# A change to a kernel

A Trainium2 kernel in Tile for eight cores. Each change is traced through the code before it is run; then its result is given, and at the end why.

## The inputs

From the reference program:

~~~python
kernel_name = 'mk_macaron_d2_jaxref_r8_b801ec'
~~~

The reference program's inputs, by name, type and shape, before any split over the cores:

~~~text
L0_attn_x: bfloat16 [1, 1024, 256]
L0_attn_Wq: bfloat16 [256, 256]
L0_attn_Wk: bfloat16 [64, 256]
L0_attn_Wv: bfloat16 [64, 256]
L0_attn_Wo: bfloat16 [256, 256]
L0_ffn_w_gate: bfloat16 [256, 8]
L0_ffn_w1: bfloat16 [8, 256, 512]
L0_ffn_w3: bfloat16 [8, 256, 512]
L0_ffn_w2: bfloat16 [8, 512, 256]
L1_attn_in_proj_w: bfloat16 [10272, 256]
L1_attn_conv_w: bfloat16 [6144, 1, 4]
L1_attn_conv_b: bfloat16 [6144]
L1_attn_dt_bias: bfloat16 [32]
L1_attn_A_log: bfloat16 [32]
L1_attn_D: bfloat16 [32]
L1_attn_norm_w: bfloat16 [4096]
L1_attn_out_proj_w: bfloat16 [256, 4096]
L1_ffn_w_gate: bfloat16 [256, 1024]
L1_ffn_w_up: bfloat16 [256, 1024]
L1_ffn_w_down: bfloat16 [1024, 256]
~~~

## The kernel

This version passes the check below. Parts that the changes do not touch are left out, as marked.

~~~python
import numpy as np
import ml_dtypes
import concourse.bass as bass
from concourse import mybir
F32 = mybir.dt.float32
BF = mybir.dt.bfloat16
I32 = mybir.dt.int32
AF = mybir.ActivationFunctionType
OP = mybir.AluOpType
AX = mybir.AxisListType
ET = mybir.EngineType
GROUPS = [list(range(8))]
def input_shard_spec():
    return {}
def _tables():
    half = 4
    inv = 1.0 / (10000.0 ** (np.arange(half, dtype=np.float32) / np.float32(half)))
    ang = np.arange(1024, dtype=np.float32)[:, None] * inv[None, :].astype(np.float32)
    c, s = np.cos(ang), np.sin(ang)
    cs = np.concatenate([c, c, -s, s], axis=1).astype(np.float32)
    cs = np.concatenate([cs, cs * np.float32(8.0 ** -0.5)], axis=1)
    cs = cs.reshape(2, 8, 64, 32).transpose(1, 0, 2, 3).reshape(8, 128, 32)
# ... lines 23 to 27 left out
        slots = [2 * ((r + q) % 4) + b for q in range(4) for b in range(2)]
# ... lines 29 to 34 left out
def kernel(tc, ins, outs):
    nc = tc.nc
    V, S, PE, GP, SY = nc.vector, nc.scalar, nc.tensor, nc.gpsimd, nc.sync
# ... lines 38 to 45 left out
    cp = es.enter_context(tc.tile_pool(name="const", bufs=1))
    wp = es.enter_context(tc.tile_pool(name="work", bufs=2))
    def T(shape, dt, name):
        return cp.tile(list(shape), dt, name=name)
    ms, eps = ExitStack(), ExitStack()
    mop = ms.enter_context(tc.tile_pool(name="moew", bufs=1))
    ep = eps.enter_context(tc.tile_pool(name="ep", bufs=1))
    xall = ep.tile([128, 4, 256], BF, name="xall")
# ... lines 54 to 62 left out
    w1 = [mop.tile([128, 2, 512], BF, name=f"w1_{e}") for e in range(8)]
    w3 = [mop.tile([128, 2, 512], BF, name=f"w3_{e}") for e in range(8)]
    w2 = [mop.tile([128, 4, 256], BF, name=f"w2_{e}") for e in range(8)]
# ... lines 66 to 68 left out
    def load_slot(ws, wv, e):
        SY.dma_start(out=ws[e][:], in_=wv[bass.ds((pid + e // 2) % 4, 1), e % 2].rearrange("a p k i -> (a p) k i"))
# ... lines 71 to 84 left out
    wq_n = mop.tile([128, 2, 256], BF, name="wq_n")
    SY.dma_start(out=wq_n[:], in_=ins["L0_attn_Wq"].rearrange("(o p) e -> p o e", p=128))
    wkv_n = mop.tile([128, 256], BF, name="wkv_n")
    SY.dma_start(out=wkv_n[0:64, :], in_=ins["L0_attn_Wk"][:, :])
    SY.dma_start(out=wkv_n[64:128, :], in_=ins["L0_attn_Wv"][:, :])
    wo_n = mop.tile([128, 2, 256], BF, name="wo_n")
# ... lines 91 to 106 left out
    def hold(tile, till):
        GP.tensor_copy(out=tile, in_=till)
    def load_mid(till):
        for ws, wv in ((w1, w1v), (w3, w3v), (w2, w2v)):
            for e in (6, 7):
                hold(ws[e][0:1, 0, 0:1], till)
        for e in (6, 7):
            load_slot(w1, w1v, e)
            load_slot(w3, w3v, e)
            load_slot(w2, w2v, e)
# ... lines 117 to 148 left out
    wgx = ep.tile([128, 2, 8, 8], F32, name="wgx")
# ... lines 150 to 155 left out
    GP.memset(nhalf[:], -0.5)
    junk = T([128, 512], BF, "junk")
    GP.memset(junk[:], 0.0)
    def warm(n, psp, name, pin=True, **kw):
        w = psp.tile([128, 512], F32, name=name, **kw)
        for _ in range(n):
            i = PE.matmul(w[:], lhsT=junk[:, 0:128], rhs=junk[:], start=True, stop=True)
            if pin:
                tc.keep_in_program_order(i)
    def layernorm(x, tag):
        st = wp.tile([128, 6], F32, name=f"st_{tag}", tag="st")
        mv = wp.tile([128, 2], F32, name=f"mv_{tag}", tag="mv")
        ve = wp.tile([128, 1], F32, name=f"ve_{tag}", tag="ve")
        r = wp.tile([128, 1], F32, name=f"rs_{tag}", tag="rstd")
        V.bn_stats(out=st[:], in_=x)
        V.bn_aggr(out=mv[:], in_=st[:])
        V.tensor_scalar(out=ve[:], in0=mv[:, 1:2], scalar1=1e-5, scalar2=None, op0=OP.add)
        GP.tensor_tensor(out=r[:], in0=ve[:], in1=nhalf[:], op=OP.pow)
        xn = wp.tile([128, 256], F32, name=f"xn_{tag}", tag="xn")
        V.tensor_scalar(out=xn[:], in0=x, scalar1=mv[:, 0:1], scalar2=r[:], op0=OP.subtract, op1=OP.mult)
        return xn
    def ln_T(x, psp, tag, want_f32=False, want_lo=False, fill=0, ftag="o"):
        if fill:
            warm(fill, psp, f"warm_{tag}", tag=ftag)
        xn = layernorm(x, tag)
        tp = psp.tile([128, 2, 128], F32, name=f"lnT_{tag}", tag="misc")
        for k in range(2):
            PE.transpose(tp[:, k, :], xn[:, k * 128:(k + 1) * 128], identf[:])
        xT = wp.tile([128, 2, 128], BF, name=f"xT_{tag}", tag="xT")
        V.tensor_copy(out=xT[:], in_=tp[:])
        if want_lo:
            xTl = wp.tile([128, 2, 128], BF, name=f"xTl_{tag}", tag="xTl")
# ... lines 188 to 191 left out
        xTf = wp.tile([128, 2, 128], F32, name=f"xTf_{tag}", tag="xTf")
        S.copy(out=xTf[:], in_=tp[:])
        return xT, xTf
    wqkvT = mop.tile([128, 2, 384], BF, name="wqkvT")
    woT = mop.tile([128, 2, 256], BF, name="woT")
    def prep_att(psw):
        for k in range(2):
            t = psw.tile([128, 3, 128], BF, name=f"wqk{k}", tag="misc")
            for o in range(2):
                PE.transpose(t[:, o, :], wq_n[:, o, k * 128:(k + 1) * 128], identb[:])
            PE.transpose(t[:, 2, :], wkv_n[:, k * 128:(k + 1) * 128], identb[:])
            V.tensor_copy(out=wqkvT[:, k, :], in_=t[:].rearrange("p a b -> p (a b)"))
        t = psw.tile([128, 2, 2, 128], BF, name="wot", tag="misc")
        for k in range(2):
            for o in range(2):
                PE.transpose(t[:, k, o, :], wo_n[:, o, k * 128:(k + 1) * 128], identb[:])
        V.tensor_copy(out=woT[:], in_=t[:].rearrange("p k a b -> p k (a b)"))
    def moe(x_in, tag, extra=None):
        x_out = T([128, 256], F32, f"xmoe_{tag}")
        with tc.psum_pool(name=f"ps_moe{tag}", bufs=2, reuse_waits="tile") as psp:
            xT, xTf = ln_T(x_in, psp, f"moe{tag}", True, fill=6)
            lg = psp.tile([128, 8], F32, name=f"lg{tag}", tag="misc")
            for k in range(2):
                PE.matmul(lg[:], lhsT=xTf[:, k, :], rhs=wgf[:, k, :], start=k == 0, stop=k == 1)
            th = wp.tile([128, 8], F32, name=f"th{tag}", tag="r8a")
            S.activation(out=th[:], in_=lg[:], func=AF.Tanh, scale=1.0 / 30.0)
            nm = wp.tile([128, 1], F32, name=f"nm{tag}", tag="r1a")
            V.tensor_reduce(out=nm[:], in_=th[:], axis=AX.X, op=OP.max)
            V.tensor_scalar(out=nm[:], in0=nm[:], scalar1=-15.0, scalar2=None, op0=OP.mult)
            ex = wp.tile([128, 8], F32, name=f"ex{tag}", tag="r8b")
            sm = wp.tile([128, 1], F32, name=f"sm{tag}", tag="r1b")
            tt = wp.tile([128, 8], F32, name=f"tt{tag}", tag="r8e")
            S.activation(out=tt[:], in_=th[:], func=AF.Tanh, scale=15.0, bias=nm[:])
            dn = wp.tile([128, 8], F32, name=f"dn{tag}", tag="r8f")
# ... lines 226 to 229 left out
            gt = wp.tile([128, 8, 8], F32, name=f"gt{tag}", tag="r64a")
            eq = wp.tile([128, 8, 8], F32, name=f"eq{tag}", tag="r64b")
# ... lines 232 to 237 left out
            rk = wp.tile([128, 8], F32, name=f"rk{tag}", tag="r8c")
            V.tensor_reduce(out=rk[:], in_=gt[:], axis=AX.X, op=OP.add)
            ri = wp.tile([128, 1], F32, name=f"ri{tag}", tag="r1c")
            V.reciprocal(out=ri[:], in_=sm[:])
            V.tensor_scalar(out=rk[:], in0=rk[:], scalar1=1.5, scalar2=0.5, op0=OP.is_lt, op1=OP.mult)
            wt = wp.tile([128, 8], F32, name=f"wt{tag}", tag="r8d")
            V.scalar_tensor_tensor(out=wt[:], in0=ex[:], scalar=ri[:], in1=rk[:], op0=OP.mult, op1=OP.mult)
            for e in range(8):
                h1 = psp.tile([128, 4, 128], F32, name=f"h1_{tag}{e}", tag="h1")
                h3 = psp.tile([128, 4, 128], F32, name=f"h3_{tag}{e}", tag="h3")
# ... lines 248 to 252 left out
                sg = wp.tile([128, 4, 128], F32, name=f"sg{tag}{e}", tag="sg")
                S.activation(out=sg[:], in_=h1[:], func=AF.Silu)
                hT = wp.tile([128, 4, 128], BF, name=f"hT{tag}{e}", tag="hT")
# ... lines 256 to 258 left out
                o = psp.tile([128, 256], F32, name=f"o{tag}{e}", tag="o")
                for m in range(4):
                    PE.matmul(o[:], lhsT=hT[:, m, :], rhs=w2[e][:, m, :], start=m == 0, stop=m == 3)
                V.scalar_tensor_tensor(out=x_out[:], in0=o[:], scalar=wt[:, e:e + 1],
                                       in1=x_in if e == 0 else x_out[:], op0=OP.mult, op1=OP.add)
        return x_out
# ... lines 265 to 290 left out
    def prep_mamba():
        def win(m0):
            def go(psw):
                t = psw.tile([128, 2, 2, 128], BF, name=f"wint{m0}", tag="misc")
                for k in range(2):
                    for m in range(2):
                        PE.transpose(t[:, k, m, :], win_n[:, m0 + m, k * 128:(k + 1) * 128], identb[:])
                S.copy(out=winT[:, :, m0:m0 + 2, :], in_=t[:])
            return go
        def wdt(psw):
            t = psw.tile([128, 2, 4], BF, name="wdtt", tag="misc")
            for k in range(2):
                PE.transpose(t[:, k, :], wdt_n[:, k * 128:(k + 1) * 128], identb[0:4, 0:4])
            S.copy(out=wdtT[:], in_=t[:])
        def wout(i):
            def go(psw):
                t = psw.tile([128, 2, 128], BF, name=f"wout{i}", tag="misc")
                for o in range(2):
                    PE.transpose(t[:, o, :], wou_n[:, o, i, :], identb[:])
                S.activation(out=woutT[:, i, :], in_=t[:].rearrange("p a b -> p (a b)"), func=AF.Copy,
                             scale=nwf[:, i:i + 1])
            return go
# ... lines 313 to 320 left out
    def ffn(x_in, tag, dt=F32, extra=()):
        extra = list(extra)
        def more(n):
            for _ in range(min(n, len(extra))):
                extra.pop(0)(psp)
        x_out = T([128, 256], dt, f"xffn_{tag}")
        with tc.psum_pool(name=f"ps_ffn{tag}", bufs=2, reuse_waits="tile") as psp:
            xT, _ = ln_T(x_in, psp, f"ffn{tag}", fill=7)
            with tc.manual_schedule(engines={ET.PE, ET.DVE}):
                o = psp.tile([128, 256], F32, name=f"fo{tag}", tag="o")
                hl, Wl, al = [], [], []
                for b in range(2):
                    g = psp.tile([128, 4, 128], F32, name=f"fg{tag}{b}", tag="h1")
                    u = psp.tile([128, 4, 128], F32, name=f"fu{tag}{b}", tag="h3")
# ... lines 335 to 339 left out
                    sg = wp.tile([128, 4, 128], F32, name=f"fsg{tag}{b}", tag="sg")
                    S.activation(out=sg[:], in_=g[:], func=AF.Silu)
                    h = wp.tile([128, 4, 128], F32, name=f"fh{tag}{b}", tag="fh")
                    V.tensor_tensor(out=h[:], in0=sg[:], in1=u[:], op=OP.mult)
                    a = wp.tile([128, 4, 128], F32, name=f"fa{tag}{b}", tag="fa")
                    S.activation(out=a[:], in_=h[:], func=AF.Abs)
                    hl.append(h)
                    al.append(a)
                warm(3 if extra else 5, psp, f"warm2_{tag}", pin=False, tag="o")
                more(2)
                hs_l = []
                for b in range(2):
                    W = psp.tile([128, 4, 128], F32, name=f"fW{tag}{b}", tag="h1")
                    PE.matmul(W[:], lhsT=onesb[0:1, :], rhs=crow[:], start=True, stop=False, skip_group_check=True)
                    Wl.append(W)
                for b in range(2):
                    a, W = al[b], Wl[b]
                    gA = wp.tile([128, 3, 128], BF, name=f"fgA{tag}{b}", tag="fgA")
                    gB = wp.tile([128, 2, 128], BF, name=f"fgB{tag}{b}", tag="fgB")
                    gC = wp.tile([128, 128], BF, name=f"fgC{tag}{b}", tag="fgC")
# ... lines 360 to 369 left out
                for b in range(2):
                    hs = wp.tile([128, 4, 128], BF, name=f"fhs{tag}{b}", tag="fhs")
# ... lines 372 to 384 left out
    def moe_split():
        xn = ep.tile([128, 4, 256], F32, name="xn_e")
        xT = ep.tile([128, 2, 4, 128], BF, name="xT_e")
        xTl = ep.tile([128, 2, 4, 128], BF, name="xTl_e")
        with tc.psum_pool(name="ps_ep", bufs=2, reuse_waits="tile") as psp:
            warm(9, psp, "warm_e", pin=False, tag="o")
            tc.keep_in_program_order(S.preload_act_table_set("sqrt_and_others"))
            rs = []
            for g in range(2):
                st = ep.tile([128, 2, 6], F32, name=f"st_e{g}")
                mv = ep.tile([128, 2, 2], F32, name=f"mv_e{g}")
                r = ep.tile([128, 2], F32, name=f"rs_e{g}")
# ... lines 397 to 402 left out
            for g in range(2):
                mv, r = rs[g]
                V.reciprocal(out=r[:], in_=r[:])
                tp = psp.tile([128, 2, 2, 128], F32, name=f"tp_e{g}", tag="misc")
# ... lines 407 to 414 left out
            lg = psp.tile([128, 4, 8], F32, name="lg_e", tag="misc")
            th = ep.tile([128, 4, 8], F32, name="th_e")
            sgs = []
            def h1(e, m):
                h = psp.tile([128, 4, 128], F32, name=f"h1e{e}{m}", tag="h1")
                for g in range(2):
                    for k in range(2):
                        PE.matmul(h[:, 2 * g:2 * g + 2, :], lhsT=w1[e][:, k, m * 128:(m + 1) * 128],
                                  rhs=xT[:, k, 2 * g:2 * g + 2, :], start=k == 0, stop=k == 1)
                sg = ep.tile([128, 4, 128], BF, name=f"sge{e}{m}")
                S.activation(out=sg[:], in_=h[:], func=AF.Silu)
                sgs.append(sg)
# ... lines 427 to 435 left out
            nm = ep.tile([128, 4], F32, name="nm_e")
            V.tensor_reduce(out=nm[:], in_=th[:], axis=AX.X, op=OP.max)
            dz = ep.tile([128, 4, 8], F32, name="dz_e")
            V.tensor_tensor(out=dz[:], in0=th[:], in1=nm[:].unsqueeze(2).to_broadcast([128, 4, 8]), op=OP.subtract)
            tt = ep.tile([128, 4, 8], F32, name="tt_e")
            S.activation(out=tt[:], in_=dz[:], func=AF.Tanh, scale=15.0)
            gt = ep.tile([128, 4, 2, 8], F32, name="gt_e")
            eq = ep.tile([128, 4, 2, 8], F32, name="eq_e")
# ... lines 444 to 450 left out
            rk = ep.tile([128, 4, 2], F32, name="rk_e")
            V.tensor_reduce(out=rk[:], in_=gt[:], axis=AX.X, op=OP.add)
            V.tensor_scalar(out=rk[:], in0=rk[:], scalar1=1.5, scalar2=0.5, op0=OP.is_lt, op1=OP.mult)
            dn = ep.tile([128, 4, 8], F32, name="dn_e")
# ... lines 455 to 457 left out
            sm = ep.tile([128, 4], F32, name="sm_e")
# ... lines 459 to 461 left out
            wt = ep.tile([128, 4, 2], BF, name="wt_e")
            V.tensor_tensor(out=wt[:], in0=rk[:], in1=sm[:].unsqueeze(2).to_broadcast([128, 4, 2]), op=OP.mult)
            h1(0, 3)
            h1(1, 0)
# ... lines 466 to 468 left out
            for e in range(2):
                wb = psp.tile([128, 4, 128], F32, name=f"wb_e{e}", tag="misc")
                for i in range(4):
                    PE.matmul(wb[:, i, :], lhsT=wt[:, i, e:e + 1].to_broadcast([128, 128]), rhs=identb[:],
                              start=True, stop=True)
                wbs.append(ep.tile([128, 4, 128], BF, name=f"wbs_e{e}"))
                S.copy(out=wbs[e][:], in_=wb[:])
            h1(1, 3)
            sgw = [ep.tile([128, 4, 128], BF, name=f"sgw_e{m}") for m in range(4)]
# ... lines 478 to 480 left out
            xw1 = ep.tile([128, 2, 4, 128], BF, name="xw_e")
            xw = [xT, xw1]
            ot = [psp.tile([128, 512], F32, name=f"ot{eh}", tag="o") for eh in range(2)]
            hTs = {}
            def h3(n):
                e, m = divmod(n, 4)
                h = psp.tile([128, 4, 128], F32, name=f"h3e{n}", tag="h3")
                for k in range(2):
                    PE.matmul(h[:], lhsT=w3[e][:, k, m * 128:(m + 1) * 128], rhs=xw[e][:, k], start=k == 0, stop=k == 1)
                hT = hTs[n] = wp.tile([128, 4, 128], BF, name=f"hTe{n}", tag="hT")
                V.tensor_tensor(out=hT[:], in0=sgs[n][:], in1=h[:], op=OP.mult)
            def o(n):
                e, m = divmod(n, 4)
                for eh in range(2):
                    PE.matmul(ot[eh][:], lhsT=w2[e][:, m, eh * 128:(eh + 1) * 128],
                              rhs=hTs[n][:].rearrange("p a f -> p (a f)"), start=n == 0, stop=n == 7)
            h3(0)
            h3(1)
            V.tensor_tensor(out=xw1[:], in0=xT[:], in1=wbs[1][:].unsqueeze(1).to_broadcast([128, 2, 4, 128]), op=OP.mult)
            for n in range(8):
                o(n)
                if n < 6:
                    h3(n + 2)
            po = ep.tile([128, 8, 2, 64], BF, name="po_e")
            pr = ep.tile([128, 8, 2, 64], BF, name="pr_e")
            for eh in range(2):
                (S.copy if eh == 0 else V.tensor_copy)(out=po[:, :, eh, :],
                                                       in_=ot[eh][:].rearrange("p (s j) -> p s j", s=8))
            with tc.collective(replica_groups=GROUPS, shared_outs=[pr[:]], sems=1, stream="moe") as cc:
                (recv,) = cc.sems
                inc = cc.remote_dma_broadcast_einops(
                    pr[:].rearrange("p r k j -> p r (k j)"), po[:].rearrange("p s k j -> p s (k j)"),
                    remote_sem=recv, rearrange="R p S f -> S p R f")
                cc.wait_inc(recv, inc, acquire=[pr[:]])
            prep_att(psp)
            warm(3, psp, "warm_f", tag="h1")
            xo = psp.tile([128, 256], F32, name="xo_e", tag="h3")
            for hf in range(2):
                ps = slice(hf * 64, hf * 64 + 64)
                for k in range(2):
                    for R in range(4):
                        PE.matmul(xo[ps, k * 128:(k + 1) * 128], lhsT=pr[:, 4 * hf + R, k, :], rhs=identb[:],
                                  start=R == 0, stop=R == 3, tile_position=(0, hf * 64))
            V.tensor_tensor(out=x1[:], in0=xo[:], in1=xs[:], op=OP.add)
            order.__exit__(None, None, None)
            load_mid(pr[0:1, 0, 0, 0:1])
    moe_split()
    eps.close()
    x2 = T([128, 256], F32, "x2")
    k0m = mop.tile([128, 128], BF, name="k0m")
    kvm = mop.tile([128, 256], BF, name="kvm")
    k0a = mop.tile([128, 8, 128], BF, name="k0a")
    vka = mop.tile([128, 8, 256], BF, name="vka")
    keys = (k0a[:], vka[:, :, 128:256])
    kp = mop.tile([128, 8, 32], BF, name="kp")
    qp = mop.tile([128, 2, 4, 4, 32], BF, name="qp")
    GP.memset(kp[:], 0.0)
    GP.memset(kp[:, :, 24:25], -1.0)
    n40 = T([128, 1], F32, "n40")
    GP.memset(n40[:], -40.0)
    GP.memset(qp[:], 0.0)
    GP.memset(kvm[:, 0:128], 1.0)
    zerob = T([128, 128], BF, "zerob")
    GP.memset(zerob[:], 0.0)
    ones32 = T([128, 128], F32, "ones32")
    GP.memset(ones32[:], 1.0)
    qT = mop.tile([128, 2, 4, 128], BF, name="qT")
    gate_t = T([1, 1], BF, "gate_t")
    with tc.psum_pool(name="ps_qkv", bufs=1, reuse_waits="tile") as psp:
        tc.keep_in_program_order(S.preload_act_table_set("sqrt_and_others"))
        xT, xTl = ln_T(x1[:], psp, "att", want_lo=True, fill=7, ftag="warm")
        order = tc.manual_schedule(engines={ET.PE, ET.Activation, ET.DVE})
        order.__enter__()
        kv = psp.tile([128, 128], F32, name="kv")
        ktp = [psp.tile([128, 128], BF, name=f"ktp{s}", **({} if s else {"tag": "misc"})) for s in (1, 0)][::-1]
        qq = psp.tile([128, 256], F32, name="qq")
        for t, c in ((kv, slice(256, 384)), (qq, slice(0, 256))):
            for i, xx in enumerate((xT, xTl)):
                for k in range(2):
                    PE.matmul(t[:], lhsT=xx[:, k, :], rhs=wqkvT[:, k, c], start=i + k == 0, stop=i + k == 2)
        wb = psp.tile([128, 512], F32, name="warm_q", tag="warm")
        def fill(n):
            for _ in range(n):
                PE.matmul(wb[:], lhsT=junk[:, 0:128], rhs=junk[:], start=True, stop=True)
        rr = mop.tile([128, 40, 8], F32, name="rr")
        r2 = mop.tile([128, 40, 8], F32, name="r2")
        sq = mop.tile([128, 40, 8], F32, name="sq")
        nrm = T([128, 40], F32, "nrm")
        cq = T([128, 32], F32, "cq")
        kd = kv[:].rearrange("p (h d) -> p h d", d=8)
        qd = qq[:].rearrange("p (h d) -> p h d", d=8)
        def rope(src, lo, o, *between):
            n = src.shape[1]
            hi = lo + n
            V.tensor_tensor(out=rr[:, lo:hi, :], in0=src,
                            in1=cst[:, o:o + 8].unsqueeze(1).to_broadcast([128, n, 8]), op=OP.mult)
            V.tensor_tensor(out=r2[:, lo:hi, 0:4], in0=src[:, :, 4:8],
                            in1=cst[:, o + 8:o + 12].unsqueeze(1).to_broadcast([128, n, 4]), op=OP.mult)
            for f in between[:1]:
                f()
            V.tensor_tensor(out=r2[:, lo:hi, 4:8], in0=src[:, :, 0:4],
                            in1=cst[:, o + 12:o + 16].unsqueeze(1).to_broadcast([128, n, 4]), op=OP.mult)
            for f in between[1:]:
                f()
            V.tensor_tensor(out=rr[:, lo:hi, :], in0=rr[:, lo:hi, :], in1=r2[:, lo:hi, :], op=OP.add)
        def gather(dst, src, stream):
            with tc.collective(replica_groups=GROUPS, shared_outs=[dst[:]], sems=1, stream=stream) as cc:
                (recv,) = cc.sems
                inc = cc.remote_dma_broadcast_einops(dst[:], src, remote_sem=recv, repeat="R p f -> S p R f")
                cc.wait_inc(recv, inc, acquire=[dst[:]])
        def q_T(psp, s, **kw):
            qtp = psp.tile([128, 4, 128], BF, name=f"qtp{s}", **kw)
            for g in range(4):
                PE.transpose(qtp[:, g, :], qp[:, s, g].rearrange("p j d -> p (j d)"), identb[:])
            V.tensor_copy(out=qT[:, s], in_=qtp[:])
        def q_parts(s):
            V.tensor_copy(out=qp[:, s, :, :, 0:8], in_=qr[s])
            GP.tensor_copy(out=qp[:, s, :, :, 16:24], in_=qr[s])
            V.tensor_tensor(out=qp[:, s, :, :, 8:16], in0=qr[s], in1=qp[:, s, :, :, 0:8], op=OP.subtract)
        qr = [rr[:, s * 16:s * 16 + 16, :].rearrange("p (j g) d -> p g j d", g=4) for s in range(2)]
        S.activation(out=sq[:, 32:40, :], in_=kd[:, 0:8], func=AF.Square)
        rope(kd[:, 0:8], 32, 0)
        kr = rr[:, 32:40, :]
        V.tensor_copy(out=kp[:, :, 0:8], in_=kr)
        S.activation(out=sq[:, 0:32, :], in_=qd, func=AF.Square)
        S.copy(out=kp[:, :, 8:16], in_=kr)
        V.tensor_tensor(out=kp[:, :, 16:24], in0=kr, in1=kp[:, :, 0:8], op=OP.subtract)
        fill(3)
        for s in range(2):
            PE.transpose(ktp[s][:], kp[:, s * 4:(s + 1) * 4, :].rearrange("p j d -> p (j d)"), identb[:])
        V.tensor_reduce(out=nrm[:, 32:40], in_=sq[:, 32:40, :], axis=AX.X, op=OP.add)
        kms = psp.tile([128, 8], F32, name="kms")
        PE.matmul(kms[:], lhsT=ones32[:], rhs=nrm[:, 32:40], start=True, stop=True)
        S.copy(out=kvm[:, 0:128].rearrange("p (h d) -> p h d", d=16)[:, :, 0:8], in_=kd[:, 8:16])
        for d in (4, 2):
            GP.tensor_tensor(out=sq[:, 0:32, 0:d], in0=sq[:, 0:32, 0:d], in1=sq[:, 0:32, d:2 * d], op=OP.add)
        GP.tensor_tensor(out=nrm[:, 0:32], in0=sq[:, 0:32, 0], in1=sq[:, 0:32, 1], op=OP.add)
        def keys_out():
            V.tensor_copy(out=k0m[:], in_=ktp[0][:])
            gather(k0a, k0m[:], "k0")
        def shifts():
            V.tensor_tensor(out=cq[:].rearrange("p (h g) -> p h g", g=4),
                            in0=nrm[:, 0:32].rearrange("p (h g) -> p h g", g=4),
                            in1=kms[:].unsqueeze(2).to_broadcast([128, 8, 4]), op=OP.mult)
            S.activation(out=cq[:], in_=cq[:], func=AF.Sqrt, scale=2.56 / 1024.0)
            S.activation(out=qp[:, :, :, :, 24], in_=cq[:].rearrange("p (s j g) -> p s g j", s=2, g=4), func=AF.Relu,
                         bias=n40[:])
            S.preload_act_table_set("exp_and_others")
        rope(qd[:, 0:16], 0, 16, keys_out, shifts)
        q_parts(0)
        V.tensor_copy(out=kvm[:, 128:256], in_=ktp[1][:])
        gather(vka, kvm[:], "vk")
        fill(4)
        q_T(psp, 0)
        fill(1)
        rope(qd[:, 16:32], 16, 16)
        q_parts(1)
        order.__exit__(None, None, None)
        gate = GP.tensor_copy(out=gate_t[:], in_=qp[0:1, 1, 0, 0, 16:17])
        with tc.issue_after(gate.ins):
            load_late(vka[0:1, 0, 0:1])
    ctok = mop.tile([128, 256], BF, name="ctok")
    cT = mop.tile([128, 2, 128], BF, name="cT")
    def attend(psp, pp, tag, check=None):
        pairs = [(s, R, jj) for s in range(2) for R in range(8) for jj in range(2)]
        oc, exs = {}, {}
        def emit_sc(n):
            s, R, jj = pairs[n]
            sc = psp.tile([128, 2, 512], F32, name=f"sc{tag}{n}", tag="sc", bufs=3)
            for j2 in range(2):
                j = jj * 2 + j2
                PE.matmul(sc[:, j2, :], lhsT=keys[s][32 * j:32 * j + 32, R, :],
                          rhs=qT[32 * j:32 * j + 32, s].rearrange("p g q -> p (g q)"), start=True, stop=True)
            exs[n] = pp.tile([128, 2, 512], BF, name=f"ex{tag}{n}", tag="ex")
            S.activation(out=exs[n][:], in_=sc[:], func=AF.Exp)
        def emit_pv(n):
            s, R, jj = pairs[n]
            if R == 0 and jj == 0:
                oc[s] = psp.tile([128, 512], F32, name=f"oc{tag}{s}", tag="oc", bufs=2)
                PE.matmul(oc[s][:], lhsT=zerob[:], rhs=qT[:, s].rearrange("p g q -> p (g q)"), start=True,
                          stop=False, skip_group_check=True)
            for j2 in range(2):
                j = jj * 2 + j2
                kv = s * 4 + j
                PE.matmul(oc[s][32 * j:32 * j + 16, :], lhsT=vka[:, R, kv * 16:kv * 16 + 16],
                          rhs=exs[n][:, j2, :], start=False, stop=R == 7, tile_position=(0, 32 * j),
                          skip_group_check=True)
        tz = {}
        def norm_a(s):
            ov = oc[s][:].rearrange("p (g q) -> p g q", g=4)
            ocs = []
            for n in range(2):
                ocs.append(wp.tile([128, 2, 128], F32, name=f"ocs{tag}{s}{n}", tag=f"ocs{n}"))
                V.tensor_copy(out=ocs[n][:], in_=ov[:, 2 * n:2 * n + 2])
            tz[s] = psp.tile([128, 4, 4, 32], F32, name=f"tz{tag}{s}", tag="oc", bufs=2)
            return ocs
        def norm_t(s, ocs, g):
            PE.transpose(tz[s][:, g].rearrange("p j d -> p (j d)"), ocs[g // 2][:, g % 2, :], identf[:])
        def norm_b(s):
            rz = wp.tile([128, 4, 4], F32, name=f"rz{tag}{s}", tag="rz")
            V.reciprocal(out=rz[:], in_=tz[s][:, :, :, 8])
            V.tensor_tensor(out=ctok[:, s * 128:(s + 1) * 128].rearrange("p (j g d) -> p g j d", j=4, g=4),
                            in0=tz[s][:, :, :, 0:8], in1=rz[:].unsqueeze(3).to_broadcast([128, 4, 4, 8]), op=OP.mult)
            if check is not None:
                zg = wp.tile([128, 4, 4], F32, name=f"zg{tag}{s}", tag="zg")
                V.tensor_scalar(out=zg[:], in0=tz[s][:, :, :, 8], scalar1=1e-30, scalar2=None, op0=OP.is_ge)
                V.scalar_tensor_tensor(out=check[:, s].rearrange("p (a b) -> p a b", a=4), in0=tz[s][:, :, :, 8],
                                       scalar=1e36, in1=zg[:], op0=OP.is_le, op1=OP.mult)
        emit_sc(0)
        emit_sc(1)
        q_T(psp, 1, tag="oc", bufs=2)
        for u in range(1, 16):
            emit_sc(2 * u)
            emit_sc(2 * u + 1)
            emit_pv(2 * u - 2)
            emit_pv(2 * u - 1)
            if u == 8:
                ocs0 = norm_a(0)
            if 10 <= u < 14:
                norm_t(0, ocs0, u - 10)
            if u == 14:
                norm_b(0)
        emit_pv(30)
        emit_pv(31)
        warm(2, psp, f"warm_t{tag}", tag="sc", bufs=3)
        ocs1 = norm_a(1)
        for g in range(4):
            norm_t(1, ocs1, g)
        warm(2, psp, f"warm_u{tag}", tag="sc", bufs=3)
        norm_b(1)
        wo_out(psp, tag, check)
    def wo_out(psp, tag, check=None):
        ct = psp.tile([128, 2, 128], BF, name=f"ct{tag}", tag="sc", bufs=3)
        ao = psp.tile([128, 256], F32, name=f"ao{tag}", tag="sc", bufs=3)
        if check is not None:
            cnt = psp.tile([1, 32], F32, name=f"cnt{tag}", tag="sc", bufs=3)
        for s in range(2):
            PE.transpose(ct[:, s, :], ctok[:, s * 128:(s + 1) * 128], identb[:])
        if check is not None:
            PE.matmul(cnt[:], lhsT=onesb[:, 0:1], rhs=check[:].rearrange("p s f -> p (s f)"), start=True, stop=True)
            V.tensor_copy(out=cT[:], in_=ct[:])
            V.tensor_reduce(out=flag[:], in_=cnt[:], axis=AX.X, op=OP.min)
        else:
            V.tensor_copy(out=cT[:], in_=ct[:])
        for s in range(2):
            PE.matmul(ao[:], lhsT=cT[:, s, :], rhs=woT[:, s, :], start=s == 0, stop=s == 1)
        V.tensor_tensor(out=x2[:], in0=ao[:], in1=x1[:], op=OP.add)
    warm_a = T([128, 1], F32, "warm_a")
    goodz = T([128, 2, 16], BF, "goodz")
    flag = T([1, 1], I32, "flag")
    with tc.psum_pool(name="ps_att", bufs=1, reuse_waits="tile") as psp, \
            tc.tile_pool(name="pexp", bufs=6) as pp, \
            tc.manual_schedule(engines={ET.PE, ET.Activation}):
        attend(psp, pp, "", goodz)
        with tc.issue_after(gate.ins):
            prep_mamba_pool()
        S.activation(out=nA[:], in_=hvf[:, 1, :], func=AF.Exp)
    good = nc.values_load(flag[0:1, 0:1], min_val=0, max_val=128)
    with tc.If(good < 128):
        rmax = T([128, 4, 4], F32, "rmax")
        with tc.tile_pool(name="redo", bufs=1) as rp, tc.For_i(0, 2, 1) as s:
            kall = rp.tile([128, 2, 8, 128], BF, name="kall")
            for n in range(2):
                V.tensor_copy(out=kall[:, n], in_=keys[n])
            qTm = rp.tile([128, 4, 128], BF, name="qTm")
            qT0 = rp.tile([128, 4, 128], BF, name="qT0")
            ks = rp.tile([128, 8, 128], BF, name="ks")
            vs = rp.tile([128, 8, 64], BF, name="vs")
            V.tensor_copy(out=qT0[:], in_=qT[:, bass.ds(s, 1)].rearrange("p a g q -> p (a g) q"))
            V.tensor_copy(out=ks[:], in_=kall[:, bass.ds(s, 1)].rearrange("p a r f -> p (a r) f"))
            V.tensor_copy(out=vs[:], in_=vka[:, :, bass.ds(s * 64, 64)])
            with tc.psum_pool(name="ps_max", bufs=1) as psp:
                for g in range(4):
                    for j in range(4):
                        rows = slice(32 * j, 32 * j + 32)
                        mx = psp.tile([128, 2, 512], F32, name=f"mx{g}{j}", tag="mx", bufs=2)
                        for R0 in range(2):
                            PE.matmul(mx[:, R0, :], lhsT=qT0[rows, g, :],
                                      rhs=ks[rows, R0 * 4:R0 * 4 + 4, :], start=True, stop=True)
                        V.tensor_reduce(out=rmax[:, g, j:j + 1], in_=mx[:].rearrange("p a b -> p (a b)"),
                                        axis=AX.X, op=OP.max)
                qs = wp.tile([128, 4, 4, 32], BF, name="qs")
                V.tensor_copy(out=qs[:], in_=qp[:, bass.ds(s, 1)].rearrange("p a g j d -> p (a g) j d"))
                V.tensor_tensor(out=qs[:, :, :, 24], in0=qs[:, :, :, 24], in1=rmax[:], op=OP.add)
                qtp = psp.tile([128, 4, 128], BF, name="qtm", tag="qtm", bufs=1)
                for g in range(4):
                    PE.transpose(qtp[:, g, :], qs[:, g].rearrange("p j d -> p (j d)"), identb[:])
                V.tensor_copy(out=qTm[:], in_=qtp[:])
            with tc.psum_pool(name="ps_att2", bufs=1) as psp, tc.tile_pool(name="pexp2", bufs=4) as pp:
                oc = psp.tile([128, 512], F32, name="ocm", tag="oc", bufs=2)
                PE.matmul(oc[:], lhsT=zerob[:], rhs=qTm[:].rearrange("p g q -> p (g q)"), start=True,
                          stop=False, skip_group_check=True)
                for R in range(8):
                    for jj in range(2):
                        sc = psp.tile([128, 2, 512], F32, name=f"scm{R}{jj}", tag="sc", bufs=2)
                        for j2 in range(2):
                            j = jj * 2 + j2
                            PE.matmul(sc[:, j2, :], lhsT=ks[32 * j:32 * j + 32, R, :],
                                      rhs=qTm[32 * j:32 * j + 32].rearrange("p g q -> p (g q)"), start=True, stop=True)
                        ex = pp.tile([128, 2, 512], BF, name=f"exm{R}{jj}", tag="ex")
                        S.activation(out=ex[:], in_=sc[:], func=AF.Exp)
                        for j2 in range(2):
                            j = jj * 2 + j2
                            PE.matmul(oc[32 * j:32 * j + 16, :], lhsT=vs[:, R, j * 16:j * 16 + 16],
                                      rhs=ex[:, j2, :], start=False, stop=R == 7, tile_position=(0, 32 * j),
                                      skip_group_check=True)
                ocs = rp.tile([128, 4, 128], F32, name="ocsm")
                V.tensor_copy(out=ocs[:], in_=oc[:].rearrange("p (g q) -> p g q", g=4))
                tz = psp.tile([128, 4, 4, 32], F32, name="tzm", tag="oc", bufs=2)
                for g in range(4):
                    PE.transpose(tz[:, g].rearrange("p j d -> p (j d)"), ocs[:, g, :], identf[:])
                rz = wp.tile([128, 4, 4], F32, name="rzm", tag="rz")
                V.reciprocal(out=rz[:], in_=tz[:, :, :, 8])
                V.tensor_tensor(out=ctok[:, bass.ds(s * 128, 128)].rearrange("p (j g d) -> p g j d", j=4, g=4),
                                in0=tz[:, :, :, 0:8], in1=rz[:].unsqueeze(3).to_broadcast([128, 4, 4, 8]), op=OP.mult)
        with tc.psum_pool(name="ps_att3", bufs=1) as psp:
            wo_out(psp, "m")
    tc.keep_in_program_order(S.preload_act_table_set("silu_and_others"))
    tc.keep_in_program_order(S.activation(out=warm_a[:], in_=zerob[:, 0:1], func=AF.Silu))
    V.tensor_scalar(out=nA[:], in0=nA[:], scalar1=-1.0, scalar2=None, op0=OP.mult)
    x3 = moe(x2[:], "b")
    ms.close()
    mam = es.enter_context(tc.tile_pool(name="mam", bufs=1, reuse_waits="tile"))
    x4 = ffn(x3[:], "a", extra=prep_mamba())
    x5 = T([128, 256], F32, "x5")
    xTa = mam.tile([128, 8, 2, 2, 64], BF, name="xTa")
    pre = mam.tile([128, 6, 1027], BF, name="pre")
    xc = mam.tile([128, 6, 1024], BF, name="xc")
    gt = mam.tile([128, 4, 1024], BF, name="gt")
    GP.memset(pre[:, :, 0:3], 0.0)
    with tc.psum_pool(name="ps_ln5", bufs=1, reuse_waits="tile") as psp:
        xT, _ = ln_T(x4[:], psp, "mam", fill=6, ftag="warm")
        with tc.collective(replica_groups=GROUPS, shared_outs=[xTa[:]], sems=1, stream="xt") as cc:
            (recv,) = cc.sems
            inc = cc.remote_dma_broadcast_einops(
                xTa[:].rearrange("p R k h j -> p R (k h j)"), xT[:].rearrange("p k f -> p (k f)"),
                remote_sem=recv, repeat="R p f -> S p R f")
            cc.wait_inc(recv, inc, acquire=[xTa[:]])
    dtf = T([128, 8, 4], F32, "dtf")
    af = T([128, 8, 4], F32, "af")
    ab = T([128, 8, 4], BF, "ab")
    dec = T([128, 8, 4], F32, "dec")
    etot = T([128, 8, 4], F32, "etot")
    epst = T([128, 1], F32, "epst")
    GP.memset(epst[:], 1e-6)
    state = [T([128, 4, 128], BF, f"state{i}") for i in range(2)]
    ta = mam.tile([128, 8, 4, 128], BF, name="ta")
    yb = ta
    Eall = mam.tile([128, 8, 2, 4, 128], BF, name="Eall")
    etI = mam.tile([128, 7, 4, 128], BF, name="etI")
    with tc.psum_pool(name="ps_mam", bufs=1, reuse_waits="tile") as psp, \
            tc.tile_pool(name="m2", bufs=3) as mp:
        def bank(name, tag, shape=(128, 4, 128), dt=F32, bufs=2):
            return psp.tile(list(shape), dt, name=name, tag=tag, bufs=bufs)
        def fill(n):
            warm = bank(f"warm{n}", "D", (128, 512))
            for _ in range(n):
                tc.keep_in_program_order(PE.matmul(warm[:], lhsT=identb[:], start=True, stop=True,
                                                   rhs=dg[:, 0].rearrange("p k f -> p (k f)")))
        fill(10)
        order = tc.manual_schedule(engines={ET.Activation})
        order.__enter__()
        tc.keep_in_program_order(S.preload_act_table_set("natural_log_exp_and_others"))
        dps = bank("dps", "X", (128, 8, 4), bufs=1)
        for c in range(8):
            hf, c4 = divmod(c, 4)
            for b in range(2):
                for k in range(2):
                    PE.matmul(dps[64 * b:64 * b + 64, c, :], lhsT=xTa[:, 2 * c4 + b, k, hf, :], rhs=wdtT[:, k, :],
                              start=k == 0, stop=k == 1, tile_position=(0, 64 * b))
        V.tensor_tensor(out=dtf[:], in0=dps[:], in1=hvf[:, 0, :].unsqueeze(1).to_broadcast([128, 8, 4]), op=OP.add)
        tx = T([128, 8, 4], F32, "tx")
        dtr = dtf[:].rearrange("p c h -> p (c h)")
        V.scalar_tensor_tensor(out=tx[:].rearrange("p c h -> p (c h)"), in0=dtr,
                               scalar=-1.0, in1=dtr, op0=OP.mult, op1=OP.min)
        S.activation(out=tx[:], in_=tx[:], func=AF.Exp)
        S.activation(out=tx[:], in_=tx[:], func=AF.Ln, bias=1.0)
        V.scalar_tensor_tensor(out=dtr, in0=dtr, scalar=0.0, in1=tx[:].rearrange("p c h -> p (c h)"),
                               op0=OP.max, op1=OP.add)
        V.tensor_tensor(out=af[:], in0=dtf[:], in1=nA[:].unsqueeze(1).to_broadcast([128, 8, 4]), op=OP.mult)
        V.tensor_copy(out=ab[:], in_=af[:])
        cum = bank("cum", "B", (128, 2, 32), bufs=1)
        PE.matmul(cum[:, 0, :], lhsT=tri[:], rhs=af[:].rearrange("p c h -> p (c h)"), start=True, stop=True)
        PE.matmul(cum[:, 1, :], lhsT=ones32[:], rhs=af[:].rearrange("p c h -> p (c h)"), start=True, stop=True)
        cums = T([128, 2, 32], F32, "cums")
        V.tensor_copy(out=cums[:], in_=cum[:])
        V.tensor_tensor(out=cums[:, 0, :], in0=cums[:, 1, :], in1=cums[:, 0, :], op=OP.subtract)
        for c in range(8):
            for h in range(4):
                eng = V if c in (0, 1, 4) else GP
                eng.tensor_scalar(out=ta[:, c, h, :], in0=tris[:], scalar1=af[:, c, h:h + 1], scalar2=1.0,
                                  op0=OP.mult, op1=OP.mult)
        def decay_vectors():
            S.activation(out=dec[:].rearrange("p c h -> p (c h)"), in_=cums[:, 0, :], func=AF.Exp)
            S.activation(out=etot[:].rearrange("p c h -> p (c h)"), in_=cums[:, 1, :], func=AF.Exp)
            V.tensor_tensor(out=dec[:], in0=dec[:], in1=dtf[:], op=OP.mult)
        def decays(c):
            for n in range(2):
                dd = bank(f"dd{c}_{n}", "D")
                for h in range(4):
                    PE.matmul(dd[:, h, :], lhsT=ta[:, c, h, :] if n == 0 else
                              ab[:, c, h:h + 1].to_broadcast([128, 128]), rhs=trib[:], start=True, stop=True)
                S.activation(out=Eall[:, c, n], in_=dd[:], func=AF.Exp)
        def proj(hf, m):
            pj = bank(f"pj{hf}{m}", "P", (128, 512))
            for k in range(2):
                PE.matmul(pj[:], lhsT=winT[:, k, m, :], rhs=xTa[:, :, k, hf, :], start=k == 0, stop=k == 1)
            if m < 4:
                S.activation(out=gt[:, m, hf * 512:(hf + 1) * 512], in_=pj[:], func=AF.Silu)
            else:
                V.tensor_copy(out=pre[:, m - 4, 3 + hf * 512:3 + (hf + 1) * 512], in_=pj[:])
        def conv(hf, m):
            mm = m - 4
            if hf == 0 and m >= 6 and m < 8:
                cs = mp.tile([128, 512], F32, name=f"cs{hf}{m}", tag="cs", bufs=2)
                V.tensor_scalar(out=cs[:], in0=pre[:, mm, hf * 512:hf * 512 + 512], scalar1=cwf[:, mm, 0:1],
                                scalar2=cbf[:, mm:mm + 1], op0=OP.mult, op1=OP.add)
                for k in range(1, 4):
                    V.scalar_tensor_tensor(out=cs[:], in0=pre[:, mm, hf * 512 + k:hf * 512 + k + 512],
                                           scalar=cwf[:, mm, k:k + 1], in1=cs[:], op0=OP.mult, op1=OP.add)
                S.activation(out=xc[:, mm, hf * 512:(hf + 1) * 512], in_=cs[:], func=AF.Silu)
                return
            spare = {(0, 4): "X", (0, 5): "B"}.get((hf, m))
            cv = bank(f"cv{hf}{m}", spare or "C", (128, 512), bufs=1 if spare else 2)
            for k in range(4):
# ... lines 906 to 910 left out
        def state_rows(c):
            ts = slice(c * 128, (c + 1) * 128)
            cpr = cprs[c] = mp.tile([128, 4, 128], BF, name=f"cpr{c}", tag="cpr", bufs=7)
            GP.tensor_tensor(out=cpr[:], in0=Eall[:, c, 1],
                             in1=xc[:, 5, ts].unsqueeze(1).to_broadcast([128, 4, 128]), op=OP.mult)
        def chunk_a(c):
# ... lines 917 to 922 left out
            xtok = xtoks[c] = mp.tile([128, 5, 128], BF, name=f"xtok{c}", tag="xtok")
            (V.tensor_copy if c < 4 else S.copy)(out=xtok[:], in_=xtp[:])
            cbm = mp.tile([128, 128], BF, name=f"cbm{c}", tag="cbm")
# ... lines 926 to 928 left out
            M = Ms[c] = mp.tile([128, 4, 128], BF, name=f"M{c}", tag="M")
            V.tensor_tensor(out=M[:], in0=Eall[:, c, 0], in1=cbm[:].unsqueeze(1).to_broadcast([128, 4, 128]),
                            op=OP.mult)
            if c < 7:
                xst = xsts[c] = mp.tile([128, 4, 128], BF, name=f"xst{c}", tag="xst")
                GP.tensor_tensor(out=xst[:], in0=xtok[:, 0:4, :],
                                 in1=dec[:, c, :].unsqueeze(2).to_broadcast([128, 4, 128]), op=OP.mult)
            xdt = xdts[c] = mp.tile([128, 4, 128], BF, name=f"xdt{c}", tag="xdt")
# ... lines 937 to 939 left out
        def chunk_b(c):
            chunk_r(c)
            chunk_y(c)
            chunk_g(c)
            chunk_s(c)
        def chunk_r(c):
            if c < 7:
                stp = bank(f"stp{c}", "D")
                PE.matmul(stp[:].rearrange("p h d -> p (h d)"), lhsT=xtoks[c][:, 4, :],
                          rhs=xsts[c][:].rearrange("p h d -> p (h d)"), start=True, stop=c == 0,
                          skip_group_check=True)
                if c > 0:
                    for h in range(4):
                        PE.matmul(stp[:, h, :], lhsT=etI[:, c, h, :], rhs=state[c % 2][:, h, :], start=False,
                                  stop=True, skip_group_check=True)
                S.copy(out=state[(c + 1) % 2][:], in_=stp[:])
        def chunk_y(c):
            ts = slice(c * 128, (c + 1) * 128)
            Y = bank(f"Y{c}", "D")
            for h in range(4):
                PE.matmul(Y[:, h, :], lhsT=xdts[c][:, h, :], rhs=Ms[c][:, h, :], start=True, stop=False)
                PE.matmul(Y[:, h, :], lhsT=dD[:, h, :], rhs=xc[:, h, ts], start=False, stop=c == 0)
                if c > 0:
                    PE.matmul(Y[:, h, :], lhsT=state[c % 2][:, h, :], rhs=cprs[c][:, h, :], start=False, stop=True)
            Ys[c] = Y
        def chunk_g(c):
            ts = slice(c * 128, (c + 1) * 128)
            V.tensor_tensor(out=yb[:, c], in0=Ys[c][:], in1=gt[:, :, ts], op=OP.mult)
        ysqs = {}
        def chunk_s(c):
            chunk_sa(c)
            chunk_sb(c)
        def chunk_sa(c):
            ysq = ysqs[c] = mp.tile([128, 4, 128], BF, name=f"ysq{c}", tag="ysq")
            if c < 3:
                V.tensor_tensor(out=ysq[:], in0=yb[:, c], in1=yb[:, c], op=OP.mult)
            else:
                S.activation(out=ysq[:], in_=yb[:, c], func=AF.Square)
        def chunk_sb(c):
            hf, c4 = divmod(c, 4)
            ysq = ysqs[c]
            ssp = bank(f"ssp{c}", "B", (128, 4), bufs=1)
            for h in range(4):
                PE.matmul(ssp[:, h:h + 1], lhsT=ysq[:, h, :], rhs=onesb[:, 0:1], start=True, stop=True)
            V.tensor_copy(out=ss[hf][:, c4 * 4:c4 * 4 + 4], in_=ssp[:])
        ssa = [T([128, 8, 16], F32, f"ssa{hf}") for hf in range(2)]
        def sums(hf):
            with tc.collective(replica_groups=GROUPS, shared_outs=[ssa[hf][:]], sems=1, stream=f"ss{hf}") as cc:
                (recv,) = cc.sems
                inc = cc.remote_dma_broadcast_einops(ssa[hf][:], ss[hf][:], remote_sem=recv, repeat="R p f -> S p R f")
                cc.wait_inc(recv, inc, acquire=[ssa[hf][:]])
        rsb = {}
        def rstd(hf):
            sm = T([128, 16, 8], F32, f"ssm{hf}")
            V.tensor_tensor(out=sm[:], in0=ssa[hf][:].rearrange("p r f -> p f r"),
                            in1=hmt.unsqueeze(1).to_broadcast([128, 16, 8]), op=OP.mult)
            vr = T([128, 16], F32, f"vr{hf}")
            V.tensor_reduce(out=vr[:], in_=sm[:], axis=AX.X, op=OP.add)
            S.activation(out=vr[:], in_=vr[:], func=AF.Sqrt, bias=epst[:])
            return vr
        def rstd_b(hf, vr):
            rsf = T([128, 16], F32, f"rsf{hf}")
            V.reciprocal(out=rsf[:], in_=vr[:])
            rsb[hf] = T([128, 16], BF, f"rsb{hf}")
            V.tensor_copy(out=rsb[hf][:], in_=rsf[:])
        ops, pos = {}, {}
        def outp(hf, c4):
# ... lines 1007 to 1012 left out
            if c4 >= 2 if hf == 0 else c4 == 1:
                rps = mp.tile([128, 4, 128], BF, name=f"rps{c}", tag="rps")
# ... lines 1015 to 1018 left out
        def outm(hf, c4):
            c = hf * 4 + c4
            if c4 == 0:
                ops[hf] = [bank(f"op{hf}{eh}", "C" if hf == 0 else "XB"[eh], (128, 512), bufs=2 - hf) for eh in range(2)]
            for eh in range(2):
                for h in range(4):
                    PE.matmul(ops[hf][eh][:, c4 * 128:(c4 + 1) * 128], lhsT=woutT[:, h, eh * 128:(eh + 1) * 128],
                              rhs=yb[:, c, h, :], start=h == 0, stop=h == 3)
        def exchange(hf):
            po = mp.tile([128, 8, 2, 64], BF, name=f"po{hf}", tag="po")
            pr = mp.tile([128, 8, 2, 64], BF, name=f"pr{hf}", tag="pr")
# ... lines 1030 to 1039 left out
        def resid(hf):
            pr = pos[hf]
            xo = bank(f"xo{hf}", "P", (128, 256))
            ps = slice(hf * 64, hf * 64 + 64)
            for k in range(2):
                for R in range(8):
                    PE.matmul(xo[ps, k * 128:(k + 1) * 128], lhsT=pr[:, R, k, :], rhs=identb[:],
                              start=R == 0, stop=R == 7, tile_position=(0, hf * 64))
            V.tensor_tensor(out=x5[ps, :], in0=xo[ps, :], in1=x4[ps, :], op=OP.add)
        def carry(c, eng):
            for h in range(4):
                eng.tensor_scalar(out=etI[:, c, h, :], in0=identb[:], scalar1=etot[:, c, h:h + 1], scalar2=1.0,
                                  op0=OP.mult, op1=OP.mult)
# ... lines 1053 to 1153 left out
~~~

## The check

Each version is built for the chip and then run in the instruction-level simulator with its race detector on. The run must end, and the outputs must be finite and agree with the reference within bounds. A version can fail by a data race, a semaphore race, a deadlock, NaN or inf, wrong values, a read of memory that it has not written, or a refusal by the build. The simulator fills memory that was never written with NaN and refuses most reads of bytes that still belong to an earlier tile. Tile gives a tile its slot at its first write; tiles of one tag take their slots in the order in which the code first writes them, while other ready work may be reordered; a deadlock over slots is found when the kernel is built. The race detector takes semaphore waits and drains, with what follows from them, as order. Queue order serves between TensorE's matmuls and transposes, except in the row-tile case below; on another engine it does not order a compute instruction's write after an earlier compute instruction's read, whatever the distance. It also counts as data races, when nothing orders them, two engines on one PSUM bank and 32-partition quadrant, reads included; two matmuls from different row tiles of one tiling mode into one bank and quadrant; and two Pool instructions in which different Q7 cores both read or both write the same 16 partitions, the cores being counted from each operand's start partition. A wait on an engine's compute instruction covers its earlier compute instructions. Most reads of SBUF or PSUM bytes last written under another tensor's name are refused, padding included.

## Change 1, to the kernel above

~~~diff
--- before.py
+++ after.py
@@ -700,9 +700,14 @@
                 norm_t(0, ocs0, u - 10)
             if u == 14:
                 norm_b(0)
+            if u >= 14:
+                if u == 14:
+                    wt = psp.tile([128, 512], F32, name=f"warm_v{tag}", tag="oc", bufs=2)
+                for _ in range(3):
+                    PE.matmul(wt[:], lhsT=junk[:, 0:128], rhs=junk[:], start=True, stop=True)
         emit_pv(30)
         emit_pv(31)
-        warm(2, psp, f"warm_t{tag}", tag="sc", bufs=3)
+        warm(3, psp, f"warm_t{tag}", tag="sc", bufs=3)
         ocs1 = norm_a(1)
         for g in range(4):
             norm_t(1, ocs1, g)
~~~

### Trace

1. Hunks, in order.
   - Hunk 1, in `attend`'s loop: at `u == 14` a new PSUM tile `wt` [128,512] F32, name `warm_v`, tag "oc", bufs=2. At u = 14 and 15, three matmuls each write it from `junk`.
   - Hunk 2: `warm(2, ...)` becomes `warm(3, ...)` on `warm_t`, tag "sc", bufs=3. One more matmul goes into the same tile.

2. Space. "sc" tiles are [128,2,512] F32 = 4096 B, two banks, times 3 = 6 banks. "oc" tiles are 512 × 4 = 2048 B, one bank, times 2. The sum is 8 banks × 2048 = 16384 B, all of PSUM. `wt` is 2048 B and shares an existing tag with the same bufs, so no bank is added.

3. Operands. `junk` is BF [128,512], written by `GP.memset(junk[:], 0.0)` long before. `lhsT=junk[:, 0:128]` is 128×128 and `rhs` is 128×512, so the output is 512 fp32 columns, exactly one bank as the Trainium skill's PSUM page demands. Both operands are bf16 in SBUF. The local name `wt` has no other use inside `attend`; `moe` and `moe_split` have their own.

4. First writes under tag "oc", by hand:
   - `qtp1` by `q_T(psp, 1, tag="oc", bufs=2)`: slot A.
   - u=1: `emit_pv(0)` writes `oc[0]` through the zerob matmul: slot B.
   - u=8: `emit_pv(14)`, `emit_pv(15)`, then `norm_a(0)` copies `oc[0]` out; `tz[0]` is declared but unwritten.
   - u=9: `emit_pv(16)` has s=1, R=0, jj=0, so `oc[1]` is written first: slot A is free after the `qT` copy.
   - u=10: `norm_t(0, ocs0, 0)` writes `tz[0]`: slot B, after both `ocs` copies.
   - u=14: `norm_b(0)` reads `tz[0]`, then `wt` is written first.
   - after the loop: `norm_t(1, ocs1, 0)` writes `tz[1]`.

5. Can `wt` find a slot at u=14, or does it wait for ever? `oc[1]` is live until `norm_a(1)`, so only slot B can serve. Its last accesses are in `norm_b(0)`: the reciprocal, the `tensor_tensor`, and the two `check` ops on `tz[s][:, :, :, 8]`. All stand in the code before the `wt` tile and depend on transposes issued at u=10..13. PE is in manual order, so it stalls at the first `wt` matmul until DVE finishes those reads. DVE needs nothing that PE issues later: its inputs are `tz[0]`, `rz`, `zg`. No cycle forms. The placement `if u == 14: norm_b(0)` ahead of the new block closes this.

6. The other end: does `tz[1]` find a slot? `wt` has its last access at u=15, after the sixth matmul. `oc[1]` is released by the two copies of `norm_a(1)`. Neither release depends on `tz[1]`, and the copies only need `emit_pv(31)`. Whichever slot is taken, the transposes can begin.

7. Does `start=True` on `wt` wreck a sum still open? By the Trainium skill's PSUM page it clears written-bits of that 2 KiB bank on the written quadrants only. `oc[1]`, still accumulating `start=False` at n=26..31, lies in slot A, another bank. `tz[0]` is finished. `tz[1]` is written by transposes, each over its own 128 columns, and nothing accumulates onto `wt`. The sums stay whole.

8. Races on slot B. DVE reads of `tz[0]` precede the `wt` writes by the slot wait. `wt` to `wt` is PE on PE from the full 128-row tile. If `tz[1]` takes slot B, its transposes are full-row too, so queue order serves; if slot A, the wait on `norm_a(1)` orders it. The K=32 row-tiled score matmuls go only to "sc" banks. `wt` is never read, so no value escapes.

9. Neighbours at u=15: `emit_sc(30)` and `emit_sc(31)` precede the last three fillers, with `emit_pv(28)` and `emit_pv(29)` between. Their "sc" slots are released by ACT exps, whose `ex` buffers (6) are released by earlier `emit_pv` calls. ACT never waits for `wt` or `norm_b(0)`, so the filler stall lengthens time only.

10. Hunk 2: `warm_t` takes an "sc" slot freed by an exp; the third matmul rewrites the first bank with `start=True`. The sequence `warm_t`, `warm_u`, `ct`, `cnt`, `ao` keeps its order and count, and `warm_t` is never read. The left-out body of `prep_mamba_pool` is not touched here.

11. Forecast: no fault was found. The riskiest new access is the first `wt` write into the bank of `tz[0]` while `oc[1]` holds the other. It is closed by `norm_b(0)` standing before it and depending on no later PE work. The version should pass.

Verdict before the run: it passes the check (chance of passing: 95 in 100).

### Result

The version passed the check.

## Why change 1 passed

A near version deadlocked:

~~~text
concourse.bass_interp.DeadlockException: Deadlock detected!
Tile warm_v13_900 (needed by I-901, InstMatmult from kernel.py::162) is waiting for a slot of tag 'oc' of pool 'ps_att' (bufs=2); all of that tag's slots are held by oc1_835, tz0_824.
If the tiles on a line above must be live at the same time, raise bufs= for their tag or give some of them another tag.
Core 0, ins I-902, InstMatmult from kernel.py::162 deadlocked waiting for instruction I-901, InstMatmult from kernel.py::162 to start in instruction I-902
Core 0, ins I-903, InstMatmult from kernel.py::678 deadlocked waiting for instruction I-902, InstMatmult from kernel.py::162 to start in instruction I-903
[cut]
~~~

From that version to this one:

~~~diff
--- before.py
+++ after.py
@@ -695,6 +695,4 @@
             emit_pv(2 * u - 2)
             emit_pv(2 * u - 1)
-            if u >= 13:
-                warm(2, psp, f"warm_v{tag}{u}", tag="oc", bufs=2)
             if u == 8:
                 ocs0 = norm_a(0)
@@ -703,4 +701,9 @@
             if u == 14:
                 norm_b(0)
+            if u >= 14:
+                if u == 14:
+                    wt = psp.tile([128, 512], F32, name=f"warm_v{tag}", tag="oc", bufs=2)
+                for _ in range(3):
+                    PE.matmul(wt[:], lhsT=junk[:, 0:128], rhs=junk[:], start=True, stop=True)
         emit_pv(30)
         emit_pv(31)
~~~

The place most likely to break is the first write of `wt` under tag "oc", which has two slots. At `u == 14` one slot holds `oc[1]`, which stays in use until the copies in `norm_a(1)`. The other holds `tz[0]`, whose last readers are the DVE ops in `norm_b(0)`. What keeps it right is that all four `norm_t(0, ...)` transposes, the PE work on `tz[0]`, stand before the block `if u >= 14:`; `norm_b(0)`, its last reader, stands before it too. PE runs in manual order, so its first filler only waits for DVE reads whose inputs, the transposes at u = 10 to 13, PE has already issued.

The near version called `warm(2, psp, f"warm_v{tag}{u}", tag="oc", bufs=2)` from `u >= 13`, ahead of the `norm_t` and `norm_b` lines. Its message names `warm_v13_900` waiting while `oc1_835, tz0_824` hold all the slots. At u = 13 the last `norm_t(0, ocs0, 3)` was still to be issued behind that filler on PE, and `tz[0]` cannot be released before it and `norm_b(0)`. The waiting I-903 at `kernel.py::678` is that transpose: counted back from the diff's line 695, line 678 is the `PE.transpose` in `norm_t`. The rule comes from the message and the check's text: a tile's first write needs a slot whose earlier tile has had its last access.

The trace in hindsight. The forecast was right. Step 5 decided it: it named both holders of the "oc" slots and found no later PE work behind the release. Step 9 is false where it says that ACT never waits for `wt` or `norm_b(0)`: the score matmuls of `emit_sc(30)` and `emit_sc(31)` stand behind the first fillers on PE, so their exps wait too, through PE. This does no harm, because `norm_b(0)` needs none of those exps. Steps 5 and 11 give the credit to the place of `norm_b(0)`; the near version shows only that PE work on `tz[0]` must not stand behind the filler, and no run here moves `norm_b(0)` alone. The near version's message confirms the two holders, `oc1` and `tz0`, and the pass settles the slot doubts of steps 5 and 6 and the race doubts of step 8 for the simulator; a run on the chip was not made. Step 10 set aside the left-out body of `prep_mamba_pool` and did not rest on it.

To carry over. When filler matmuls take a slot of a shared PSUM tag inside a manually ordered PE stream, list the tiles holding that tag at the first write and, if they hold all its slots, check that at least one of them needs no PE work standing later in the code before its release.
